# A change to a kernel

A Trainium2 kernel in raw Bass. Each change is traced through the code before it is run; then its result is given, and at the end why.

## The inputs

From the reference program:

~~~python
kernel_name = 'mk_adaln_d2_jaxref_r8_f1f854'
~~~

The reference program's inputs, by name, type and shape:

~~~text
L0_attn_hidden_states: float32 [2, 512, 512]
L0_attn_wq: float32 [512, 512]
L0_attn_bq: float32 [512]
L0_attn_wk: float32 [512, 512]
L0_attn_bk: float32 [512]
L0_attn_wv: float32 [512, 512]
L0_attn_bv: float32 [512]
L0_attn_wl: float32 [512, 512]
L0_attn_bl: float32 [512]
L0_ffn_base_w: float32 [512, 512]
L0_ffn_base_b: float32 [512]
L0_ffn_A: float32 [64, 512]
L0_ffn_B: float32 [16, 512, 64]
L0_ffn_router_w: float32 [16, 512]
L0_c: float32 [2, 512]
L0_wmod: float32 [512, 3072]
L1_attn_w_qa: float32 [512, 192]
L1_attn_g_qa: float32 [192]
L1_attn_w_qb: float32 [192, 6144]
L1_attn_w_kva: float32 [512, 128]
L1_attn_g_kva: float32 [64]
L1_attn_w_kvb: float32 [64, 8192]
L1_attn_w_o: float32 [4096, 512]
L1_ffn_W: float32 [512, 512]
L1_ffn_lora_A: float32 [32, 512]
L1_ffn_lora_B: float32 [512, 32]
L1_ffn_magnitude: float32 [512]
L1_c: float32 [2, 512]
L1_wmod: float32 [512, 3072]
~~~

## The kernel

This version passes the check below. Parts that the changes do not touch are left out, as marked.

~~~python
from contextlib import ExitStack
import concourse.bass as bass
from concourse import mybir
P = 128
F32 = mybir.dt.float32
F32R = mybir.dt.float32r
U32 = mybir.dt.uint32
ALU = mybir.AluOpType
ACT = mybir.ActivationFunctionType
AX = mybir.AxisListType
B, S, D = 2, 512, 512
TOK = B * S
TILES = TOK // P
TPB = S // P
KC = D // P
QD = P // 32
# ... lines 17 to 23 left out
NH, QR, KVR, RD, ND, VD = 32, 192, 64, 64, 128, 128
QREST = QR - P
CQ = QR + KVR + RD
HP = NH // 2
UNITS = 2 * NH
COUPLES = NH
FFN_COUPLES = 8
AB_K = 2 * P + D
AB = AB_K + 2 * KVR
# ... lines 33 to 41 left out
class Chain:
    def __init__(self, eng, sem, n=0):
        self.eng, self.sem, self.n = eng, sem, n
    def __call__(self, ins):
        self.n += 1
        ins.then_inc(self.sem, 1)
        self.eng.wait_ge(self.sem, self.n)
def split_matmuls(pe, out, pairs, first=True, last=True):
    n = len(pairs)
    for i, ((xh, xl), (wh, wl)) in enumerate(pairs):
        pe.matmul(out, xh, wh, start=first and i == 0, stop=False)
        pe.matmul(out, xh, wl, start=False, stop=False)
        mm = pe.matmul(out, xl, wh, start=False, stop=last and i == n - 1)
    return mm
def megakernel(nc, a, out):
    x_dram = a["x"].rearrange("(t p) d -> p t d", p=P)
    out_dram = out.rearrange("(t p) d -> p t d", p=P)
    with ExitStack() as whole:
        def sb(name, shape, dt=F32, ctx=whole):
            return ctx.enter_context(nc.sbuf_tensor(name, shape, dt))
        def sem(name):
            return whole.enter_context(nc.semaphore(name))
# ... lines 64 to 66 left out
        ident = sb("ident", [P, P])
# ... lines 68 to 236 left out
            s_ps = sem("s_ps")
            max_done = sem("max_done")
            sub_done = sem("sub_done")
            exp_done = sem("exp_done")
            eT_done = sem("eT_done")
            o_ps = sem("o_ps")
# ... lines 243 to 359 left out
                    def exps(t):
                        act.wait_ge(sub_done, 2 * t + 2)
                        if t >= 1:
                            act.wait_ge(eT_done, t)
                        act.activation(e_s[:, :, :], s_sub[:, :, :], ACT.Exp, scale=float(HD0) ** -0.5).then_inc(exp_done, 1)
# ... lines 365 to 546 left out
                    def scores(t):
                        pe.wait_ge(kbd_done, t + 1)
                        pe.wait_ge(turned, 3 * t + 1 + Q_)
                        for n in range(32):
                            j, g, at = n // HB, n % QD, n // QD % QD
                            if n % HB == 0 and t >= 1:
                                pe.wait_ge(sub_done, 2 * t - 1 + j)
                            mm = pe.matmul(s_bank[j][32 * g:32 * g + 32, at * P:(at + 1) * P], qT[:, n, :], k_bd[:, n, :],
                                           start=True, stop=True)
                            if n % HB == HB - 1:
                                mm.then_inc(s_ps, 1)
                    def context(t):
                        pe.wait_ge(eT_done, t + 1)
                        pe.wait_ge(vbd_done, t + 1)
                        w = QD * VW
                        for m in range(32):
                            j, g, at = m // HB, m % QD, m // QD % QD
                            if m % HB == 0 and t >= 1:
                                pe.wait_ge(on_done, 2 * t - 1 + j)
                            mm = pe.matmul(o_bank[j][32 * g:32 * g + 32, at * w:(at + 1) * w], eT[:, m, :],
                                           v_bd[:, t % 2, 8 * g + m // QD, :, :].rearrange("p a b -> p (a b)"), start=True, stop=True)
                            if m % HB == HB - 1:
                                mm.then_inc(o_ps, 1)
# ... lines 570 to 660 left out
        with ExitStack() as ph:
# ... lines 662 to 713 left out
            with nc.Block() as block:
# ... lines 715 to 865 left out
                def _(pe):
                    def project(t):
# ... lines 868 to 872 left out
                        for c in range(KC):
                            mm = pe.matmul(r_bank[t % 2][:, 0:R0 + E0], nrm.f[:, c, :], wr[:, c, :],
# ... lines 875 to 882 left out
                    def turn(t):
                        pe.wait_ge(z_done, t + 1)
                        for j in range(2):
                            if t >= 1:
                                pe.wait_ge(zlo_done, 2 * t - 1 + j)
                            for c in range(4):
                                e = 2 * (4 * j + c)
                                mm = pe.transpose(z_bank[j][:, c * P:(c + 1) * P],
                                                  z[:, t % 2, e:e + 2, :].rearrange("p e r -> p (e r)"), ident[:, :])
                            mm.then_inc(zT_ps, 1)
                    def experts(t, j):
                        pe.wait_ge(zlo_done, 2 * t + j + 1)
                        mm = split_matmuls(pe, y_bank[t % 2][:, :], [
# ... lines 896 to 899 left out
                    def rows(c):
                        pe.wait_ge(ab_ev, 2 * c + 2)
                        for i in (2 * c, 2 * c + 1):
                            pe.wait_ge(wm_in[i % 3], 16 * (i // 3 + 1))
                            for k in range(KC):
                                mm = pe.matmul(m_bank[32 * k:32 * k + 32, (i % 2) * 2 * P:(i % 2 + 1) * 2 * P],
                                               wide1[:, k, :], wm[i % 3][:, k, :], start=True, stop=True)
                            mm.then_inc(row1_ps, 1)
                    def columns(c):
                        pe.wait_ge(row1_ev, c + 1)
                        for m in range(KC):
                            mm = pe.matmul(sel_ps[:, m * B:(m + 1) * B], mrow1[:, m * P:(m + 1) * P], sel[:, :],
# ... lines 912 to 937 left out
        with ExitStack() as ph:
            xk_hi = sb("xk_hi", [P, 3, TOK], F32R, ph)
            xk_lo = sb("xk_lo", [P, 2, TOK], F32R, ph)
            c_all = sb("c_all", [P, TILES, KVR], F32, ph)
            cosq, sinq = stage_flat[:, 2 * D + 2 * S:2 * D + 3 * S], stage_flat[:, 2 * D + 3 * S:2 * D + 4 * S]
            with ExitStack() as pr:
# ... lines 944 to 955 left out
                sq_done = sem("sq_done")
# ... lines 957 to 964 left out
                pT, c_bank, k_bank = bank[0], bank[1:3], bank[3:5]
# ... lines 966 to 969 left out
                with nc.Block() as block:
# ... lines 971 to 978 left out
                    def _(act):
# ... lines 980 to 984 left out
                        for t in range(TILES + 1):
                            if t + 1 < TILES:
                                nrm.act_h(act, t + 1, pT)
                            if t < TILES:
# ... lines 989 to 1000 left out
                                act.activation(rms[:, t % 2, 0:1], ssq[:, t % 2, 0:1], ACT.Sqrt,
                                               scale=1.0 / QR).then_inc(ssq_done, 1)
                                act.activation(rms[:, t % 2, 1:2], ssq[:, t % 2, 1:2], ACT.Sqrt,
                                               scale=1.0 / KVR).then_inc(ssq_done, 1)
# ... lines 1005 to 1013 left out
                            if (n := gate_at(t)) is not None:
                                act.wait_ge(gate1_ps, n + 1)
                                act.activation(gate[:, n // 2, n % 2, :], gate_bank[:, :], ACT.Copy).then_inc(gate1_done, 1)
# ... lines 1017 to 1021 left out
                    def _(dve):
# ... lines 1023 to 1025 left out
                        for k in range(KC):
                            dve.wait_ge(split2_hi, wc_base + k + 1)
                            dve.tensor_tensor(wc_lo[:, k, :], raw_c[:, k, :], wc_hi[:, k, :].bitcast(F32),
                                              ALU.subtract).then_inc(split2_lo, 1)
                        link = Chain(dve, chain)
                        for t in range(TILES + 1):
                            if t + 2 < TILES:
                                nrm.dve_xn(dve, t + 2)
                            if t < TILES:
# ... lines 1035 to 1049 left out
                                dve.tensor_tensor(kk[:, s2, KVR:P], ra[:, :], rb[:, :], ALU.add).then_inc(kk_done, 1)
                                dve.wait_ge(kk_done, t + 1)
                                dve.tensor_scalar_add(ssq[:, s2, :], ssq[:, s2, :], 0.0).then_inc(rms_done, 1)
                            if t >= 1:
# ... lines 1054 to 1059 left out
                                dve.tensor_tensor(xk_hi[QREST:P, 1, ts], kb[QREST:P, P:2 * P],
                                                  xk_hi[QREST:P, 1, ts].bitcast(F32), ALU.subtract).then_inc(xklo_done, 1)
                    @block.tensor
                    def _(pe):
                        def turn(t):
# ... lines 1065 to 1070 left out
                            pe.transpose(kb[:, 2 * P:3 * P], kk[:, t % 2, :], ident[:, :]).then_inc(xkT_ps, 1)
                        nrm.pe_xT(pe, 0, pT)
                        pe.wait_ge(split2_lo, wc_base + KC)
                        for t in range(TILES + 1):
# ... lines 1075 to 1087 left out
                            if (n := gate_at(t)) is not None:
                                if n >= 1:
                                    pe.wait_ge(gate1_done, n)
                                for c in range(KC):
                                    mm = pe.matmul(gate_bank[:, c * P:(c + 1) * P],
                                                   bc(mod_b3[:, (GA, GB)[n // 2] + c, n % 2:n % 2 + 1], [P, P]), ident[:, :],
                                                   start=True, stop=True)
                                mm.then_inc(gate1_ps, 1)
            T_SLOTS, P_SLOTS, RING = 3, 4, 6
# ... lines 1097 to 1102 left out
            q_hi = sb("q_hi", [P, 2, S], F32R, ph)
            q_lo = sb("q_lo", [P, 2, S], F32R, ph)
            nmax = sb("nmax", [P, RING], F32, ph)
            rsum = sb("rsum1", [P, RING], F32, ph)
            rinv = sb("rinv", [P, RING], F32, ph)
            prob_own = sb("prob", [P, RING - 2, S], F32, ph)
            prob = [prob_own[:, n, :] for n in range(RING - 2)] + [stage_flat[:, 0:S], stage_flat[:, S:2 * S]]
            blk = sb("blk", [P, T_SLOTS, TPB, TPB, P], F32, ph)
            pT_own = sb("pT", [P, 2, QD, TPB * P], F32, ph)
            pT_e = raw_e[:, :, :].rearrange("p (s g) n -> p s g n", s=2)
            pT = [pT_own[:, 0], pT_own[:, 1], pT_e[:, 0], pT_e[:, 1]]
            cT_hi = sb("cT_hi", [P, S], F32R, ph)
            cT_lo = sb("cT_lo", [P, S], F32R, ph)
# ... lines 1116 to 1118 left out
            blo_done = sem("blo_done")
# ... lines 1120 to 1125 left out
            s_ps = sem("s1_ps")
            max_done = sem("max1_done")
            exp_done = sem("exp1_done")
            rinv_done = sem("rinv_done")
            norm_pool = sem("norm1_pool")
            norm_act = sem("norm1_act")
            blk_done = sem("blk_done")
            pT_in = [sem(f"pT_in{n}") for n in range(P_SLOTS)]
            pv_ps = sem("pv_ps")
            chi_done = sem("chi_done")
            clo_done = sem("clo_done")
            o_ps = sem("o1_ps")
# ... lines 1138 to 1140 left out
            s_bank, q_bank, ct_bank, o_bank = bank[0:2], bank[2], bank[3], bank[4:8]
# ... lines 1142 to 1145 left out
            w_sq = wq_part(7, KC).rearrange("p (k n) -> p k n", k=KC)
            norm, ones = wq_part(11), wq_part(12)[:, 0:P]
            WQ_FREE, WB_FREE = HP + 13, HP + 12
            w_eff, factor, f_x = wb_all[:, 0:KC, :], wb_all[:, 4:6, :], wb_all[:, 6:8, :]
            f_h = wb_all[:, 8:10, :].rearrange("p s (k n) -> p s k n", k=KC)
            y_g = wb_all[:, 10:12, :]
# ... lines 1152 to 1154 left out
            weff_done = sem("weff_done")
            wsq_done = sem("wsq_done")
            norm_ps = sem("norm_ps")
            norm_done = sem("norm_done")
            factor_chain = sem("factor_chain")
# ... lines 1160 to 1162 left out
            f_xn = sem("f_xn")
            f_xT = sem("f_xT")
            f_hf = sem("f_hf")
# ... lines 1166 to 1175 stand in the diff
            MOVE_LAG = TPB + TURN_LAG
            ROPE_AT = {0: 0, 2: 1}
# ... lines 1178 to 1184 stand in the diff
            def placed(at, s):
                j, r = s // 8 - 2, s % 8
                return (j, at[r]) if r in at and 0 <= j < COUPLES else None
            def norm_ready(eng, s):
                if s % TPB == ACT_NORM:
                    eng.wait_ge(norm_act, s // TPB + 1)
                else:
                    eng.wait_ge(norm_pool, s // TPB * (TPB - 1) + s % TPB + 1)
            def pT_ready(eng, u):
                eng.wait_ge(pT_in[u % P_SLOTS], 16 * QD * QD * (u // P_SLOTS + 1))
            def by_block(f):
                return f.rearrange("p (t g q) -> p g t q", t=TPB, g=QD)
            def move_ready(eng, u):
                eng.wait_ge(blk_done, TPB * (u + 1))
                if u >= P_SLOTS:
                    eng.wait_ge(pv_ps, 2 * (u // 2 - 1))
            def move(eng, u, g, jj):
                return eng.dma_start(pT[u % P_SLOTS][32 * jj:32 * jj + 32, g, :],
                                     blk[32 * g:32 * g + 32, u % T_SLOTS, jj, :, :].rearrange("p k q -> p (k q)"))
            with nc.Block() as block:
                @block.sync
                def _(sp):
                    def swap(u):
                        sp.wait_ge(qrot, 2 * u + 1)
                        ge(sp, qsum, u)
                        sp.dma_start(qu[KVR:KVR + 32, :], qs[32:64, :]).then_inc(swap_in, 16)
# ... lines 1211 to 1217 stand in the diff
                                swap(u + 4)
                            move(sp, u, n // QD, n % QD).then_inc(pT_in[u % P_SLOTS], 16)
                        k = u - 40
# ... lines 1221 to 1223 left out
                        if k == KC:
                            sp.wait_ge(wlo_done, HP + 7)
                            sp.dma_start(fa, a["fa1"]).then_inc(w_in, 16)
                            sp.dma_start(fb, a["fb1"]).then_inc(w_in, 16)
                            sp.dma_start(mag, bc(a["mag1"], [P, D])).then_inc(w_in, 16)
                    for t in range(TILES):
                        sp.wait_ge(x4_done, t + 1)
                        sp.dma_start(out_dram[:, t, :], x[:, t, :]).then_inc(stored, 16)
                    sp.wait_ge(stored, 16 * TILES)
                @block.tensor
                def _(pe):
                    def project(u):
                        b, p, e = u // NH, u // 2, u % 2
# ... lines 1237 to 1240 left out
                        ge(pe, qrot, 2 * u)
                        pe.matmul(q_bank[:, :], hi[:, 0, :], xk_hi[:, 0, ts], start=True, stop=False)
                        pe.matmul(q_bank[:, :], hi[:, 0, :], xk_lo[:, 0, ts], start=False, stop=False)
                        pe.matmul(q_bank[:, :], lo[:, 0, :], xk_hi[:, 0, ts], start=False, stop=False)
                        pe.matmul(q_bank[:, :], hi[:, 1, :], xk_hi[:, 1, ts], start=False, stop=False)
                        pe.matmul(q_bank[:, :], lo[:, 1, :], xk_hi[:, 1, ts], start=False, stop=True).then_inc(q_ps, 1)
                    def scores(s):
                        u, st = s // TPB, s % TPB
                        b = u // NH
                        if st == 0:
                            pe.wait_ge(qlo_done, u + 1)
                        ge(pe, exp_done, s - 1)
                        q = slice(st * P, (st + 1) * P)
                        sbk, ks = s_bank[s % 2][:, :], slice(b * S, (b + 1) * S)
                        pe.matmul(sbk, q_hi[:, u % 2, q], xk_hi[:, 2, ks], start=True, stop=False)
                        pe.matmul(sbk, q_hi[:, u % 2, q], xk_lo[:, 1, ks], start=False, stop=False)
                        pe.matmul(sbk, q_lo[:, u % 2, q], xk_hi[:, 2, ks], start=False, stop=True).then_inc(s_ps, 1)
                    def context(j, kts):
                        b = j // HP
# ... lines 1260 to 1266 stand in the diff
                                               pT[(2 * j + e) % P_SLOTS][:, :, kt * P:(kt + 1) * P],
                                               start=(kt == 0), stop=(kt == TPB - 1))
                        mm.then_inc(pv_ps, 1)
                    def project_out(j, tiles):
                        b, p = j // HP, j % HP
                        if tiles[0] == 0:
                            pe.wait_ge(clo_done, j + 1)
                            pe.wait_ge(blo_done, j + 1)
                        for n in tiles:
# ... lines 1276 to 1278 left out
                            pe.matmul(o_bank[n][:, :], cT_hi[:, ts], b_hi[:, :], start=(p == 0), stop=False)
                            pe.matmul(o_bank[n][:, :], cT_hi[:, ts], b_lo[:, :], start=False, stop=False)
                            mm = pe.matmul(o_bank[n][:, :], cT_lo[:, ts], b_hi[:, :], start=False, stop=(p == HP - 1))
                        mm.then_inc(o_ps, 1)
                    def lora(k):
                        if k == 0:
                            pe.wait_ge(qrot, 2 * UNITS)
                            pe.wait_ge(w_in, 16 * (KC + 3))
                        else:
                            pe.wait_ge(weff_done, k)
# ... lines 1289 to 1325 stand in the diff
                            context(*g)
                        if (g := placed(OUT_AT, s)) is not None:
# ... lines 1328 to 1341 stand in the diff
                @block.vector
                def _(dve):
                    def rotate(u, part):
                        if part == 0:
                            dve.wait_ge(q_ps, u + 1)
                            ge(dve, swap_in, 32 * u)
                            dve.tensor_tensor(qs[:, :], q_bank[KVR:P, :], sinq[KVR:P, :], ALU.mult).then_inc(qrot, 1)
                        else:
                            ge(dve, qlo_done, u)
                            dve.tensor_tensor(qf[:, :], q_bank[:, :], cosq[:, :], ALU.mult).then_inc(qrot, 1)
                    def row_max(s):
                        dve.wait_ge(s_ps, s + 1)
                        ge(dve, exp_done, s - RING + 1)
                        dve.tensor_reduce(nmax[:, s % RING:s % RING + 1], s_bank[s % 2][:, :], AX.X, ALU.max,
                                          negate=True).then_inc(max_done, 1)
                    def row_inv(s):
                        dve.wait_ge(exp_done, s + 2)
                        for n in (s - RING, s + 1 - RING):
                            if n >= 0:
                                norm_ready(dve, n)
                        dve.reciprocal(rinv[:, s % RING:s % RING + 2], rsum[:, s % RING:s % RING + 2]).then_inc(rinv_done, 1)
                    def turn(s):
                        u, st = s // TPB, s % TPB
                        norm_ready(dve, s)
                        if st == 0 and u >= T_SLOTS:
                            pT_ready(dve, u - T_SLOTS)
                        dve.transpose(blk[:, u % T_SLOTS, :, :, 32 * st:32 * st + 32].rearrange("p j k q -> p k j q"),
                                      prob[s % RING]).then_inc(blk_done, 1)
                    def gated(b, n):
                        dve.wait_ge(o_ps, 2 * HP * (b + 1) - 1 + n // 2)
                        dve.tensor_tensor(o_bank[n][:, :], o_bank[n][:, :], gate[:, 0, b, :], ALU.mult).then_inc(og_done, 1)
                    def added(b, n):
# ... lines 1374 to 1379 stand in the diff
                        dve.wait_ge(ba_ps, k + 1)
                        dve.tensor_tensor(w_eff[:, k, :], q_bank[:, :], w_raw[:, k, :], ALU.add).then_inc(weff_done, 1)
                    def variance(t):
                        dve.wait_ge(stat_done, 3 * TILES + t + 1)
                        dve.bn_aggr(mv[:, t, :], stats[:, t, :]).then_inc(f_var, 1)
                    def tile_rstd(t0, t1):
                        dve.wait_ge(f_std, t1)
                        dve.reciprocal(rstd[:, t0:t1], rstd[:, t0:t1]).then_inc(f_rstd, t1 - t0)
                    def tile_xn(t):
                        dve.wait_ge(f_rstd, t + 1)
                        if t >= 2:
# ... lines 1391 to 1400 stand in the diff
                    def tile_gate(t):
                        dve.wait_ge(y_ps, t + 1)
                        if t >= 2:
                            dve.wait_ge(x4_done, t - 1)
                        dve.tensor_tensor(y_g[:, t % 2, :], y_bank[t % 2][:, :], factor[:, t // TPB, :],
                                          ALU.mult).then_inc(yg_done, 1)
                    def stats_of(t):
                        dve.wait_ge(x3_done, t + 1)
                        tile_stats(dve, t)
                    dve.wait_ge(acc_set, 1)
# ... lines 1411 to 1444 stand in the diff
                        if 0 <= n < TPB:
                            gated(0, n)
                        if n in (11, 15, 19, 23):
# ... lines 1448 to 1453 stand in the diff
                    added(1, 1)
                    for t in (4, 5):
                        stats_of(t)
                    for t in (4, 5):
                        variance(t)
# ... lines 1459 to 1466 stand in the diff
                        stats_of(t)
# ... lines 1468 to 1479 stand in the diff
                        ge(act, q_ps, 2 * j)
                        p = j % HP
                        act.activation(w_hi[:, :, :, :], wq_all[:, 2 * p:2 * p + 2, :, :], ACT.Copy).then_inc(whi_done, 1)
                    def out_weights(j):
                        ge(act, o_ps, 2 * j)
                        act.activation(b_hi[:, :], wb_all[:, j % HP, :], ACT.Copy).then_inc(bhi_done, 1)
                    def q_round(u):
                        act.wait_ge(qsum, u + 1)
                        ge(act, s_ps, (u - 1) * TPB)
                        act.activation(q_hi[:, u % 2, :], qf[:, :], ACT.Copy).then_inc(qhi_done, 1)
                    def exps(s):
                        act.wait_ge(max_done, s + 1)
                        ge(act, blk_done, s - RING + 1)
                        ge(act, rinv_done, (s - RING) // 2 + 1)
                        act.activation(prob[s % RING], s_bank[s % 2][:, :], ACT.Exp,
                                       bias=nmax[:, s % RING:s % RING + 1],
                                       accum_out=rsum[:, s % RING:s % RING + 1]).then_inc(exp_done, 1)
                    def w_square(k):
                        if k == 0:
                            act.wait_ge(wlo_done, WQ_FREE)
                        act.wait_ge(weff_done, k + 1)
                        act.activation(w_sq[:, k, :], w_eff[:, k, :], ACT.Square).then_inc(wsq_done, 1)
                    def tile_std(t0, t1):
                        act.wait_ge(f_var, t1)
                        act.activation(rstd[:, t0:t1], mv[:, t0:t1, 1], ACT.Sqrt, bias=eps[:, 0:1]).then_inc(f_std, t1 - t0)
                    def column_norm():
                        act.wait_ge(norm_ps, 1)
                        act.activation(norm, n_bank[:, :], ACT.Sqrt).then_inc(norm_done, 1)
                    def tile_h(t):
                        b = t // TPB
                        act.wait_ge(f_xT, t + 1)
                        if t >= 2:
                            act.wait_ge(y_ps, t - 1)
                        for c in range(KC):
# ... lines 1514 to 1567 stand in the diff
                    def weights(j):
                        p = j % HP
                        pool.wait_ge(whi_done, j + 1)
                        pool.tensor_tensor(w_lo[:, :, :, :], wq_all[:, 2 * p:2 * p + 2, :, :],
                                           w_hi[:, :, :, :].bitcast(F32), ALU.subtract).then_inc(wlo_done, 1)
                    def out_weights(j):
                        pool.wait_ge(bhi_done, j + 1)
                        pool.tensor_tensor(b_lo[:, :], wb_all[:, j % HP, :], b_hi[:, :].bitcast(F32),
                                           ALU.subtract).then_inc(blo_done, 1)
                    def q_sum(u):
                        pool.wait_ge(qrot, 2 * u + 2)
                        pool.wait_ge(swap_in, 32 * (u + 1))
                        pool.tensor_tensor(qf[:, :], qf[:, :], qu[:, :], ALU.add).then_inc(qsum, 1)
                    def q_rest(u):
                        pool.wait_ge(qhi_done, u + 1)
                        pool.tensor_tensor(q_lo[:, u % 2, :], qf[:, :], q_hi[:, u % 2, :].bitcast(F32),
                                           ALU.subtract).then_inc(qlo_done, 1)
                    def normalize(s):
# ... lines 1586 to 1599 stand in the diff
                        if s == 0:
# ... lines 1601 to 1614 stand in the diff
    import numpy as np
    inv = (1.0 / 10000.0 ** (np.arange(0, RD, 2, dtype=np.float32) / np.float32(RD))).astype(np.float32)
    ang = np.outer(np.arange(S, dtype=np.float32), inv).astype(np.float32)
# ... lines 1618 to 1625 left out
    return {
        "ident": np.eye(P, dtype=np.float32),
# ... lines 1628 to 1673 left out
~~~

## The check

Each version is built for the chip and then run in the instruction-level simulator with its race detector on. The run must end, and the outputs must be finite and agree with the reference within bounds. A version can fail by a data race, a semaphore race, a deadlock, NaN or inf, wrong values, a read of memory that it has not written, or a refusal by the build. The simulator fills memory that was never written with NaN and refuses most reads of bytes that still belong to an earlier tile. The race detector takes semaphore waits and drains, with what follows from them, as order. Queue order serves between TensorE's matmuls and transposes, except in the row-tile case below; on another engine it does not order a compute instruction's write after an earlier compute instruction's read, whatever the distance. It also counts as data races, when nothing orders them, two engines on one PSUM bank and 32-partition quadrant, reads included; two matmuls from different row tiles of one tiling mode into one bank and quadrant; and two Pool instructions in which different Q7 cores both read or both write the same 16 partitions, the cores being counted from each operand's start partition. A wait on an engine's compute instruction covers its earlier compute instructions. Most reads of SBUF or PSUM bytes last written under another tensor's name are refused, padding included.

## Change 1, to the kernel above

~~~diff
--- before.py
+++ after.py
@@ -1166,10 +1166,21 @@
             y_ps = sem("y_ps")
             yg_done = sem("yg_done")
             x4_done = sem("x4_done")
+            tr_ps = sem("tr_ps")
+            tr_done = sem("tr_done")
+            sq_done = sem("sq_sum_done")
+            fwhi_done = sem("fwhi_done")
+            fwlo_done = sem("fwlo_done")
+            f_hi = sem("f_hi")
+            f_lo = sem("f_lo")
             BA_AT = {247: 0, 249: 1, 251: 2, 253: 3}
-            XT_AT = {259: 0, 263: 1, 267: 2, 271: 3}
-            Y_AT = {263: (0,), 267: (1,), 271: (2, 3)}
             n_bank, y_bank = s_bank[0], (s_bank[1], s_bank[0])
+            LAST = UNITS - 1
+            tr_bank = (s_bank[0], q_bank, s_bank[1], q_bank)
+            fw_hi = xk_lo[:, :, :].rearrange("p c s -> p (c s)").rearrange("p (k n) -> p k n", k=KC)
+            fw_lo = xk_hi[:, :, :].rearrange("p c s -> p (c s)")[:, 0:KC * D].rearrange("p (k n) -> p k n", k=KC)
+            fh_hi = q_hi[:, :, :].rearrange("p s (k n) -> p s k n", k=KC)
+            fh_lo = q_lo[:, :, :].rearrange("p s (k n) -> p s k n", k=KC)
             ACT_NORM = 3
             TURN_LAG = 3
             SYNC_GROUPS = 2
@@ -1178,7 +1189,6 @@
             PV_AT = {1: (0, 1), 3: (2, 3)}
             OUT_AT = {6: (0, 1), 7: (2, 3)}
             ROUNDS = TPB * UNITS
-            STEPS = 8 * (COUPLES + 2) + 1
             def ge(eng, s_, v):
                 if v > 0:
                     eng.wait_ge(s_, v)
@@ -1211,7 +1221,7 @@
                         sp.dma_start(qu[KVR + 32:P, :], qs[0:32, :]).then_inc(swap_in, 16)
                     for u in range(4):
                         swap(u)
-                    for u in range(UNITS):
+                    for u in range(LAST):
                         move_ready(sp, u)
                         for n in range(SYNC_GROUPS * QD):
                             if n == 6 and u + 4 < UNITS:
@@ -1260,7 +1270,10 @@
                         if kts[0] == 0:
                             ge(pe, clo_done, j)
                             for e in range(2):
-                                pT_ready(pe, 2 * j + e)
+                                if 2 * j + e < LAST:
+                                    pT_ready(pe, 2 * j + e)
+                                else:
+                                    pe.wait_ge(tr_done, TPB)
                         for kt in kts:
                             for e in range(2):
                                 mm = pe.matmul(ct_bank[e * KVR:(e + 1) * KVR, :], c_all[:, b * TPB + kt, :],
@@ -1289,37 +1302,59 @@
                         pe.matmul(q_bank[:, :], fa[:, k * P:(k + 1) * P], fb, start=True, stop=True).then_inc(ba_ps, 1)
                     def sum_squares():
                         pe.wait_ge(ones_set, 1)
-                        pe.wait_ge(wsq_done, KC)
-                        pe.wait_ge(exp_done, ROUNDS - 1)
-                        for k in range(KC):
-                            mm = pe.matmul(n_bank[:, :], ones, w_sq[:, k, :], start=(k == 0), stop=(k == KC - 1))
-                        mm.then_inc(norm_ps, 1)
+                        pe.wait_ge(sq_done, KC - 1)
+                        pe.wait_ge(tr_done, 1)
+                        pe.matmul(n_bank[:, :], ones, w_sq[:, 0, :], start=True, stop=True).then_inc(norm_ps, 1)
+                    def last_T(st):
+                        s = LAST * TPB + st
+                        norm_ready(pe, s)
+                        if st == 0:
+                            pe.wait_ge(exp_done, ROUNDS - 1)
+                        elif st == 1:
+                            pe.wait_ge(weff_done, KC)
+                        elif st == 2:
+                            pe.wait_ge(exp_done, ROUNDS)
+                        else:
+                            pe.wait_ge(tr_done, 2)
+                        for kt in range(TPB):
+                            mm = pe.transpose(tr_bank[st][:, kt * P:(kt + 1) * P], prob[s % RING][:, kt * P:(kt + 1) * P],
+                                              ident[:, :])
+                        mm.then_inc(tr_ps, 1)
                     def tile_T(t):
                         pe.wait_ge(f_xn, t + 1)
                         if t == 0:
-                            pe.wait_ge(weff_done, KC)
+                            pe.wait_ge(tr_done, TPB)
                         else:
                             pe.wait_ge(f_hf, t)
                         for c in range(KC):
                             mm = pe.transpose(q_bank[:, c * P:(c + 1) * P], f_x[:, t % 2, c * P:(c + 1) * P], ident[:, :])
                         mm.then_inc(f_xT, 1)
                     def tile_y(t):
-                        pe.wait_ge(f_hf, t + 1)
+                        if t < TPB:
+                            pe.wait_ge(f_hf, t + 1)
+                        else:
+                            pe.wait_ge(f_lo, t - TPB + 1)
                         if t == 0:
-                            pe.wait_ge(exp_done, ROUNDS)
+                            pe.wait_ge(tr_done, 3)
                         elif t == 1:
                             pe.wait_ge(norm_done, 1)
                         else:
                             pe.wait_ge(yg_done, t - 1)
-                        for c in range(KC):
-                            mm = pe.matmul(y_bank[t % 2][:, :], f_h[:, t % 2, c, :], w_eff[:, c, :],
-                                           start=(c == 0), stop=(c == KC - 1))
+                        if t < TPB:
+                            for c in range(KC):
+                                mm = pe.matmul(y_bank[t % 2][:, :], f_h[:, t % 2, c, :], w_eff[:, c, :],
+                                               start=(c == 0), stop=(c == KC - 1))
+                        else:
+                            if t == TPB:
+                                pe.wait_ge(fwlo_done, KC)
+                            mm = split_matmuls(pe, y_bank[t % 2][:, :], [
+                                ((fh_hi[:, t % 2, c, :], fh_lo[:, t % 2, c, :]), (fw_hi[:, c, :], fw_lo[:, c, :]))
+                                for c in range(KC)])
                         mm.then_inc(y_ps, 1)
                     project(0)
                     project(1)
-                    for s in range(STEPS):
-                        if s < ROUNDS:
-                            scores(s)
+                    for s in range(ROUNDS):
+                        scores(s)
                         if s % TPB == 0 and s // TPB + 2 < UNITS:
                             project(s // TPB + 2)
                         if (g := placed(PV_AT, s)) is not None:
@@ -1328,14 +1363,23 @@
                             project_out(*g)
                         if s in BA_AT:
                             lora(BA_AT[s])
-                        if s == ROUNDS + 3:
-                            sum_squares()
-                        if s in XT_AT:
-                            tile_T(XT_AT[s])
-                        for t in Y_AT.get(s, ()):
-                            tile_y(t)
-                    tile_T(TPB)
-                    for t in range(TPB, TILES):
+                    last_T(0)
+                    last_T(1)
+                    context(COUPLES - 2, (0, 1))
+                    context(COUPLES - 2, (2, 3))
+                    sum_squares()
+                    last_T(2)
+                    last_T(3)
+                    context(COUPLES - 1, (0, 1))
+                    context(COUPLES - 1, (2, 3))
+                    tile_T(0)
+                    project_out(COUPLES - 2, (0, 1))
+                    project_out(COUPLES - 2, (2, 3))
+                    tile_T(1)
+                    tile_y(0)
+                    project_out(COUPLES - 1, (0, 1))
+                    project_out(COUPLES - 1, (2, 3))
+                    for t in range(1, TILES):
                         if t + 1 < TILES:
                             tile_T(t + 1)
                         tile_y(t)
@@ -1374,6 +1418,26 @@
                         i = TPB * b + n
                         dve.wait_ge(og_done, i + 1)
                         dve.tensor_tensor(x[:, i, :], o_bank[n][:, :], x[:, i, :], ALU.add).then_inc(x3_done, 1)
+                    def last_turn(st):
+                        dve.wait_ge(tr_ps, st + 1)
+                        if st == 0:
+                            dve.wait_ge(pv_ps, 2 * (COUPLES - 2))
+                        dve.tensor_copy(pT[LAST % P_SLOTS].rearrange("p g (k t q) -> p t k g q", k=TPB, t=TPB)[:, st],
+                                        tr_bank[st].rearrange("p (k g q) -> p k g q", k=TPB, g=QD)).then_inc(tr_done, 1)
+                    def add_squares():
+                        for k in range(1, KC):
+                            dve.wait_ge(wsq_done, k + 1)
+                            if k > 1:
+                                dve.wait_ge(sq_done, k - 1)
+                            dve.tensor_tensor(w_sq[:, 0, :], w_sq[:, 0, :], w_sq[:, k, :], ALU.add).then_inc(sq_done, 1)
+                    def context_rest(j):
+                        dve.wait_ge(chi_done, j + 1)
+                        dve.tensor_tensor(by_block(cT_lo[:, :]), ct_bank[:, :].rearrange("p (g t q) -> p g t q", g=QD, t=TPB),
+                                          by_block(cT_hi[:, :].bitcast(F32)), ALU.subtract).then_inc(clo_done, 1)
+                    def tile_lo(t):
+                        dve.wait_ge(f_hi, t - TPB + 1)
+                        dve.tensor_tensor(fh_lo[:, t % 2, :, :], f_h[:, t % 2, :, :], fh_hi[:, t % 2, :, :].bitcast(F32),
+                                          ALU.subtract).then_inc(f_lo, 1)
                     def w_sum(k):
                         if k == 0:
                             dve.wait_ge(blo_done, WB_FREE)
@@ -1391,10 +1455,11 @@
                             dve.wait_ge(f_xT, t - 1)
                         dve.tensor_scalar(f_x[:, t % 2, :], x[:, t, :], mv[:, t, 0:1], rstd[:, t:t + 1],
                                           ALU.subtract, ALU.mult).then_inc(f_xn, 1)
-                    def factors():
-                        link = Chain(dve, factor_chain)
+                    link = Chain(dve, factor_chain)
+                    def norm_inverse():
                         dve.wait_ge(norm_done, 1)
                         link(dve.reciprocal(norm, norm))
+                    def factors():
                         link(dve.tensor_tensor(norm, norm, mag, ALU.mult))
                         for b in range(B):
                             link(dve.tensor_tensor(factor[:, b, :], norm, gate[:, 1, b, :], ALU.mult))
@@ -1411,34 +1476,18 @@
                     for u in (0, 1):
                         for part in range(2):
                             rotate(u, part)
-                    for s in range(STEPS):
-                        if s < ROUNDS:
-                            row_max(s)
-                        if s % 2 == 0 and 2 <= s <= ROUNDS:
+                    for s in range(ROUNDS):
+                        row_max(s)
+                        if s % 2 == 0 and 2 <= s:
                             row_inv(s - 2)
-                        if TURN_LAG <= s < ROUNDS + TURN_LAG:
+                        if TURN_LAG <= s < LAST * TPB + TURN_LAG:
                             turn(s - TURN_LAG)
                         if s % TPB in ROPE_AT and s // TPB + 2 < UNITS:
                             rotate(s // TPB + 2, ROPE_AT[s % TPB])
-                        if s % 8 == 4 and 0 <= s // 8 - 2 < COUPLES:
-                            j = s // 8 - 2
-                            dve.wait_ge(chi_done, j + 1)
-                            dve.tensor_tensor(by_block(cT_lo[:, :]), ct_bank[:, :].rearrange("p (g t q) -> p g t q", g=QD, t=TPB),
-                                              by_block(cT_hi[:, :].bitcast(F32)), ALU.subtract).then_inc(clo_done, 1)
+                        if s % 8 == 4 and 0 <= s // 8 - 2:
+                            context_rest(s // 8 - 2)
                         if s - 1 in BA_AT:
                             w_sum(BA_AT[s - 1])
-                        if s == ROUNDS + 2:
-                            tile_rstd(0, TPB)
-                            tile_xn(0)
-                            tile_xn(1)
-                        if s == ROUNDS + 4:
-                            factors()
-                        if s == ROUNDS + 7:
-                            tile_xn(2)
-                            tile_gate(0)
-                        if s == ROUNDS + 11:
-                            tile_xn(3)
-                            tile_gate(1)
                         n = s - 8 * (HP + 2)
                         if 1 <= n <= TPB:
                             added(0, n - 1)
@@ -1448,6 +1497,22 @@
                             stats_of(n // TPB - 2)
                         if n in (27, 31, 35, 39):
                             variance(n // TPB - 6)
+                    last_turn(0)
+                    row_inv(ROUNDS - 2)
+                    last_turn(1)
+                    add_squares()
+                    last_turn(2)
+                    last_turn(3)
+                    context_rest(COUPLES - 2)
+                    tile_rstd(0, TPB)
+                    tile_xn(0)
+                    tile_xn(1)
+                    norm_inverse()
+                    context_rest(COUPLES - 1)
+                    factors()
+                    tile_xn(2)
+                    tile_gate(0)
+                    tile_xn(3)
                     gated(1, 0)
                     gated(1, 1)
                     added(1, 0)
@@ -1459,8 +1524,8 @@
                     gated(1, 2)
                     gated(1, 3)
                     tile_rstd(4, 6)
+                    tile_gate(1)
                     tile_xn(4)
-                    tile_xn(5)
                     added(1, 2)
                     added(1, 3)
                     for t in (6, 7):
@@ -1468,12 +1533,19 @@
                     for t in (6, 7):
                         variance(t)
                     tile_gate(2)
+                    tile_xn(5)
                     tile_rstd(6, 8)
+                    tile_lo(4)
                     tile_gate(3)
                     for t in range(4, TILES):
+                        if t + 1 < TILES:
+                            tile_lo(t + 1)
                         if t + 2 < TILES:
                             tile_xn(t + 2)
                         tile_gate(t)
+                    dve.wait_ge(yg_done, TILES)
+                    dve.tensor_tensor(x[:, TILES - 1, :], x[:, TILES - 1, :], y_g[:, (TILES - 1) % 2, :],
+                                      ALU.add).then_inc(x4_done, 1)
                 @block.scalar
                 def _(act):
                     def weights(j):
@@ -1514,54 +1586,71 @@
                             a_ = act.activation(f_h[:, t % 2, c, :], q_bank[:, c * P:(c + 1) * P], ACT.Identity,
                                                 bias=mod_b3[:, SB + c, b:b + 1], scale=mod_b3[:, CB + c, b:b + 1])
                         a_.then_inc(f_hf, 1)
+                        if t >= TPB:
+                            act.wait_ge(f_hf, t + 1)
+                            act.activation(fh_hi[:, t % 2, :, :], f_h[:, t % 2, :, :], ACT.Copy).then_inc(f_hi, 1)
+                    def w_round(k):
+                        act.wait_ge(weff_done, k + 1)
+                        act.activation(fw_hi[:, k, :], w_eff[:, k, :], ACT.Copy).then_inc(fwhi_done, 1)
+                    def norm_row(n):
+                        act.wait_ge(rinv_done, n // 2 + 1)
+                        act.activation(prob[n % RING], prob[n % RING], ACT.Copy,
+                                       scale=rinv[:, n % RING:n % RING + 1]).then_inc(norm_act, 1)
+                    def moves(m, jj):
+                        if jj == 0:
+                            move_ready(act, m)
+                        for g in range(SYNC_GROUPS, QD):
+                            move(act, m, g, jj).then_inc(pT_in[m % P_SLOTS], 16)
+                    def context_round(j):
+                        act.wait_ge(pv_ps, 2 * (j + 1))
+                        ge(act, o_ps, 2 * j)
+                        act.activation(by_block(cT_hi[:, :]), ct_bank[:, :].rearrange("p (g t q) -> p g t q", g=QD, t=TPB),
+                                       ACT.Copy).then_inc(chi_done, 1)
                     weights(0)
                     q_round(0)
-                    for s in range(STEPS):
+                    for s in range(ROUNDS):
                         u, st = s // TPB, s % TPB
-                        if s < ROUNDS:
-                            exps(s)
+                        if s == ROUNDS - 1:
+                            moves(LAST - 1, 0)
+                        exps(s)
                         if st == 0 and u + 1 < UNITS:
                             q_round(u + 1)
-                        if st == (ACT_NORM + 2) % TPB and 1 <= u <= UNITS:
-                            n = s - 2
-                            act.wait_ge(rinv_done, n // 2 + 1)
-                            act.activation(prob[n % RING], prob[n % RING], ACT.Copy,
-                                           scale=rinv[:, n % RING:n % RING + 1]).then_inc(norm_act, 1)
-                        if 0 <= (s - MOVE_LAG) // TPB < UNITS:
-                            m, jj = (s - MOVE_LAG) // TPB, (s - MOVE_LAG) % TPB
-                            if jj == 0:
-                                move_ready(act, m)
-                            for g in range(SYNC_GROUPS, QD):
-                                move(act, m, g, jj).then_inc(pT_in[m % P_SLOTS], 16)
+                        if st == (ACT_NORM + 2) % TPB and 1 <= u:
+                            norm_row(s - 2)
+                        if MOVE_LAG <= s < ROUNDS - 1:
+                            moves((s - MOVE_LAG) // TPB, (s - MOVE_LAG) % TPB)
                         if s == 0:
                             weights(1)
                         if s % 8 == 4 and s // 8 + 2 < COUPLES:
                             weights(s // 8 + 2)
-                        if s % 8 == 0 and 0 <= s // 8 - 2 < COUPLES:
+                        if s % 8 == 0 and 0 <= s // 8 - 2:
                             out_weights(s // 8 - 2)
-                        if s % 8 == 3 and 0 <= s // 8 - 2 < COUPLES:
-                            j = s // 8 - 2
-                            act.wait_ge(pv_ps, 2 * (j + 1))
-                            ge(act, o_ps, 2 * j)
-                            act.activation(by_block(cT_hi[:, :]), ct_bank[:, :].rearrange("p (g t q) -> p g t q", g=QD, t=TPB),
-                                           ACT.Copy).then_inc(chi_done, 1)
-                        if s - 2 in BA_AT:
-                            w_square(BA_AT[s - 2])
-                        if s == ROUNDS + 1:
-                            tile_std(0, TPB)
-                        if s == ROUNDS + 3:
-                            act.wait_ge(blo_done, WB_FREE)
-                            column_norm()
-                            tile_h(0)
-                        if s == ROUNDS + 7:
-                            tile_h(1)
-                        if s == ROUNDS + 11:
-                            tile_h(2)
+                        if s % 8 == 3 and 0 <= s // 8 - 2:
+                            context_round(s // 8 - 2)
+                        if s - 1 in BA_AT:
+                            w_square(BA_AT[s - 1])
+                    norm_row(ROUNDS - 1)
+                    for jj in range(1, TPB):
+                        moves(LAST - 1, jj)
+                    context_round(COUPLES - 2)
+                    tile_std(0, TPB)
+                    out_weights(COUPLES - 2)
+                    act.wait_ge(blo_done, WB_FREE)
+                    column_norm()
+                    act.wait_ge(s_ps, ROUNDS)
+                    w_round(0)
+                    w_round(1)
+                    context_round(COUPLES - 1)
+                    tile_h(0)
+                    out_weights(COUPLES - 1)
+                    tile_h(1)
+                    w_round(2)
+                    w_round(3)
+                    tile_h(2)
+                    tile_std(4, 6)
                     tile_h(3)
-                    tile_std(4, 6)
-                    tile_h(4)
                     tile_std(6, 8)
-                    for t in range(5, TILES):
+                    for t in range(TPB, TILES):
                         tile_h(t)
                 @block.gpsimd
                 def _(pool):
@@ -1586,14 +1675,18 @@
                         pool.wait_ge(rinv_done, s // 2 + 1)
                         pool.tensor_tensor(prob[s % RING], prob[s % RING],
                                            bc(rinv[:, s % RING:s % RING + 1], [P, S]), ALU.mult).then_inc(norm_pool, 1)
+                    def w_rest(k):
+                        pool.wait_ge(fwhi_done, k + 1)
+                        pool.tensor_tensor(fw_lo[:, k, :], w_eff[:, k, :], fw_hi[:, k, :].bitcast(F32),
+                                           ALU.subtract).then_inc(fwlo_done, 1)
                     pool.memset(qu[:, :], 0.0).then_inc(acc_set, 1)
                     weights(0)
                     q_sum(0)
                     q_rest(0)
                     q_sum(1)
-                    for s in range(STEPS):
+                    for s in range(ROUNDS):
                         u, st = s // TPB, s % TPB
-                        if 2 <= s < ROUNDS + 2 and (s - 2) % TPB != ACT_NORM:
+                        if 2 <= s and (s - 2) % TPB != ACT_NORM:
                             normalize(s - 2)
                         if st == 0 and u + 1 < UNITS:
                             q_rest(u + 1)
@@ -1601,14 +1694,21 @@
                             weights(1)
                         if s % 8 == 4 and s // 8 + 2 < COUPLES:
                             weights(s // 8 + 2)
-                        if s % 8 == 0 and 0 <= s // 8 - 2 < COUPLES:
+                        if s % 8 == 0 and 0 <= s // 8 - 2:
                             out_weights(s // 8 - 2)
                         if st == 3 and u + 2 < UNITS:
                             q_sum(u + 2)
                         if s == ROUNDS - 12:
                             pool.wait_ge(wlo_done, WQ_FREE)
                             pool.memset(ones, 1.0).then_inc(ones_set, 1)
-                    for t in range(TILES):
+                    normalize(ROUNDS - 2)
+                    out_weights(COUPLES - 2)
+                    w_rest(0)
+                    w_rest(1)
+                    out_weights(COUPLES - 1)
+                    w_rest(2)
+                    w_rest(3)
+                    for t in range(TILES - 1):
                         pool.wait_ge(yg_done, t + 1)
                         pool.tensor_tensor(x[:, t, :], x[:, t, :], y_g[:, t % 2, :], ALU.add).then_inc(x4_done, 1)
 def _constants():
~~~

### Trace

1. The hunks in order.
   - New semaphores `tr_ps` through `f_lo`; `tr_bank` over `s_bank` and `q_bank`; `fw_hi`/`fw_lo` over `xk_lo`/`xk_hi`; `fh_hi`/`fh_lo` over `q_hi`/`q_lo`.
   - `STEPS` goes, and main loops end at ROUNDS = 256.
   - SP moves units 0..62 only, and `context` waits `tr_done` for unit 63.
   - PE: one-matmul `sum_squares`, `last_T`, split `tile_y` for t>=4, explicit tail.
   - DVE: `last_turn`, `add_squares`, `context_rest`, `tile_lo`, `norm_inverse`, reordered tail, and a final add into `x[:, 7, :]` that increments `x4_done`.
   - ACT: `w_round`, `norm_row`, `moves`, `context_round`, reordered tail.
   - Pool: `w_rest`, and the `x4_done` loop shortened to t = 0..6.

2. Values: UNITS 64, LAST 63, COUPLES 32, TPB 4, RING 6. Does every unit still turn? DVE turns s-3 for s = 3..254, which is rounds 0..251, units 0..62. `blk_done` ends at 252, and `move_ready` of unit 62 asks 4*63 = 252. ACT moves s = 7..254 give units 0..61; (62,0) comes at s = 255 and (62,1..3) after the loop. Complete.

3. Does `moves(62, 0)` before `exps(255)` deadlock? It needs turn(251) at DVE s = 254, hence `norm_act` 63 (ACT s = 253) and `exp_done` 254. It also needs `pv_ps` 60, from PE s = 249 and 251. None needs exps(255). It closes.

4. Bank reuse by `last_T`.
   - st 0 writes `s_bank[0]` after `exp_done` 255; exps(254) read it, itself after `max_done`.
   - st 1 writes `q_bank` after `weff_done` 4.
   - st 2 waits `exp_done` 256.
   - st 3 waits `tr_done` 2.
   - `norm_ready` asks `norm_pool` 190, 191, 192 and `norm_act` 64. Pool makes 3*64 = 192 and ACT makes 64.
   - `sum_squares` reuses `s_bank[0]` after `tr_done` 1, `tile_y(0)` uses `s_bank[1]` after `tr_done` 3, and `tile_T(0)` uses `q_bank` after `tr_done` 4.

   No conflict.

5. Is the layout equal? The old path puts key 32*jj+c of tile k at partition 32*jj+c, column [g, k*128+32*st+r]. PE transposes put the key on the partition, with row 32g+r at bank column k*128+32g+r. `last_turn` copies (k, g, q) to (g, k*128+32*st+q), the same place. Slot 3 was last read by couple 29, and `pv_ps` 60 covers it. The values agree. Whether `tr_bank[st]` takes `.rearrange` without `[:, :]` depends on the left-out `bank`; nothing printed says it does not.

6. Squares: k = 1 waits `wsq_done` 2; k = 2 and 3 wait `sq_done` 1 and 2; PE waits 3. ACT's `w_square(k)` at s = 248, 250, 252, 254 waits the DVE `w_sum(k)` of the same s. That needs exps only up to s-1. It closes.

7. Aliases: `fw_hi` is 2*1024 = 4*512 columns; `fw_lo` takes the first 2048 of 3072. ACT waits `s_ps` 256 before `w_round(0)`, which covers scores(255) and PE's earlier projects. Pool follows `fwhi_done`, and `fh_hi` and `fh_lo` follow ACT. Reuse at t = 6: ACT waits `y_ps` 5, so y(4) is finished, and y(4) waited `f_lo` 1. `fwlo_done` 4 precedes the first split matmul. Each byte is written before its read.

8. Tail progress.
   - PE context(30) needs `clo_done` 30, from DVE s = 252.
   - context(31) needs `tr_done` 4 and `clo_done` 31; `context_rest(30)` follows `context_round(30)`, which wants `pv_ps` 62 and `o_ps` 60. Both are earlier.
   - `context_round(31)` wants `o_ps` 62, from project_out(30), issued after `tile_T(0)`. That needs `f_xn` 1, issued by DVE before `norm_inverse`.
   - project_out(31) needs `clo_done` 32 and `blo_done` 32. Pool gets there after `fwhi_done` 2, which ACT gives earlier.

9. FFN trips.
   - `tile_y(3)` needs `yg_done` 2, and `tile_gate(1)` now stands before `tile_xn(4)`.
   - tile_T(4) needs `f_xn` 5 and `f_hf` 4; tile_h(3) follows tile_std(4,6), whose `f_var` 6 is earlier on DVE.
   - DVE t = 4: `tile_lo(5)` needs f_hi 2, from tile_h(5), from tile_T(5), issued before y(4).
   - t = 6: `tile_lo(7)` needs tile_T(7), which needs `f_xn` 8, from DVE t = 5.

   No cycle is found.

10. Now `x4_done`. Pool: `for t in range(TILES - 1): pool.wait_ge(yg_done, t + 1)`, then the add into x[t] with `.then_inc(x4_done, 1)`. That is seven increments, the last for x[6]. DVE: `dve.wait_ge(yg_done, TILES)`, then the add into x[7] with `.then_inc(x4_done, 1)`. Does anything put DVE's increment after Pool's seventh?

11. DVE's waits on this semaphore are in `tile_gate`: `if t >= 2: dve.wait_ge(x4_done, t - 1)`. For t = 7 that is 6, so only x[0]..x[5] are known complete. `yg_done` 8 is DVE's own count and says nothing of Pool. Pool's x[6] add starts after `yg_done` 7 and can still be running when DVE adds x[7]. Through PE, y(7) waits `yg_done` 6, also no Pool event. The increments for x[6] and x[7] are unordered.

12. The consumer is `sp.wait_ge(x4_done, t + 1)` followed by the store of x[t]. At t = 6 it asks 7. Six Pool increments plus either Pool's seventh or DVE's meets it. If DVE's lands first, SP stores x[6] while Pool may still write it. The Trainium skill ("Trainium Architecture — The Big Picture") has engines run in parallel and synchronize only through semaphores, so nothing else orders them. The t = 7 wait asks all eight and is sound.

13. Other shared counts: `pT_in` is raised by SP and ACT DMAs but waited only at full multiples of 256, and `move_ready` separates rounds by `pv_ps`. `tr_done`, `sq_done`, `f_hi`, `f_lo`, `fwhi_done` and `fwlo_done` have one incrementing engine each.

14. Weighing: arithmetic, layout, bank reuse and progress close. The fault is the wait for `x4_done` 7, which increments of two engines can meet. It is present on every schedule as missing order, even if Pool usually finishes first. The implied data race on x[6] is its consequence. The forecast is a semaphore race reported on `x4_done`.

Verdict before the run: it fails with a semaphore race (chance of passing: 5 in 100).

### Result

The version failed with a semaphore race.

~~~text
SemaphoreRace: DVE (I-9837) increments semaphore 240:x4_done from 7 to 8 and is not ordered after SP (I-4986)'s wait for it >= 7, which can be met by Pool (I-12956) (incremented it to 7) and also by this update: on hardware the wait may pass after either.
~~~

## Trying a fix

Steps 10 to 12 found this fault. The message's Pool I-12956 is the seventh increment, from the `x[6]` add; DVE I-9837 is the final `x[7]` add; SP I-4986 is its wait at t = 6. DVE must wait for Pool's seven increments.

~~~diff
--- before.py
+++ after.py
@@ -1545,4 +1545,5 @@
                         tile_gate(t)
                     dve.wait_ge(yg_done, TILES)
+                    dve.wait_ge(x4_done, TILES - 1)
                     dve.tensor_tensor(x[:, TILES - 1, :], x[:, TILES - 1, :], y_g[:, (TILES - 1) % 2, :],
                                       ALU.add).then_inc(x4_done, 1)
~~~

Pool alone can supply counts 1 to 7, so a DVE wait for 7 orders the eighth increment after every increment that SP's wait for 7 counts. Pool's seventh add needs only `yg_done` 7, which DVE gives before this wait, so no cycle arises. The waits in `tile_gate` ask at most 6 and stay sound. The remaining risk is a second fault in the rearranged tail, hidden by the first; the traced aliases and bank handovers show none. Chance of passing: 90 in 100.

The patched version passed the check.

The pass confirms the cause and shows no second fault behind it; the patched version was not run on a chip. The patch cures the fault: DVE's increment now follows all seven of Pool's, so SP's wait at t = 6 needs Pool's add into x[6]. It gives up the overlap of DVE's x[7] add with that Pool add. Giving the last add back to Pool would also serve, but undo part of the change.

## Why change 1 failed

Where every increment adds 1, as on `x4_done`, an increment that a wait for at least a count did not count must be ordered after that wait, or after the increments it counted. The checker's message applies this rule, and the Trainium skill's architecture page agrees that engines synchronize only through semaphores. Before the change Pool alone raised `x4_done`. A chip could be harmed: SP can store x[6] before Pool has finished it. How often is not run.

The trace in hindsight. The forecast was right, and steps 10 to 12, which decided it, hold. Step 5 left open whether `tr_bank[st].rearrange` is accepted, since the definition of `bank` is left out; the failing version was built and simulated, and the patched version keeps that line, so the doubt closes. The pass also settles, for the checker, the bank reuse, aliases, layout and tail progress of steps 2 to 9. The data race on x[6] named in step 14 is not in the patched version.

To carry over. When the last of a series of increments moves to another engine, check each wait below the final total: if the moved increment is ordered neither after that wait nor after the increments that it counts, the wait can pass early.
